# Two residual attention layers with group normalisation and relative-position terms

A Trainium2 kernel in raw Bass, and a series of changes to it. Each change is traced through the code, then its result is given.

The kernel runs `LAYERS * B` = 8 image passes, and in each pass the normalised activations are multiplied by weights that ACT and Pool split into a high part (`w_high`) and a low part (`w_low`). PE writes query, key and value tiles into the PSUM pairs `D(0)` to `D(3)`, of two banks each, and ACT and DVE evacuate them; relative-position products are copied into the query buffers between the query and key tiles. Twelve heads then run as six pairs: PE computes maximum tiles, scores and value products in the order of `ORDER`, ACT computes the exponentials, DVE takes maxima and low parts, and Pool splits operands and normalises. A projection, a residual add and the next image's group statistics close each pass. Each engine runs its own instruction stream, and counted semaphores order the engines, some of them started with free counts by DVE.

## The inputs

The reference program's inputs, by name, type and shape:

~~~text
x: float32 [4, 32, 32, 768]
L0_conv_Wqkv: float32 [768, 2304]
L0_conv_Wproj: float32 [768, 768]
L0_conv_bproj: float32 [768]
L0_conv_rel_pos_h: float32 [63, 64]
L0_conv_rel_pos_w: float32 [63, 64]
L1_conv_qkv_w: float32 [768, 2304]
L1_conv_qkv_b: float32 [2304]
L1_conv_proj_w: float32 [768, 768]
L1_conv_proj_b: float32 [768]
L1_conv_rel_pos_h: float32 [95, 64]
L1_conv_rel_pos_w: float32 [95, 64]
~~~

## The kernel

This version passes the check below. Parts that the changes do not touch are left out, as marked.

~~~python
from contextlib import ExitStack
import concourse.bass as bass
from concourse import mybir
F32 = mybir.dt.float32
F32R = mybir.dt.float32r
ALU = mybir.AluOpType
ACT = mybir.ActivationFunctionType
AX_X = mybir.AxisListType.X
P = 128
LAYERS, B, HW, C = 2, 4, 32, 768
S = HW * HW
HEADS, HD = 12, 64
PAIRS = HEADS // 2
CT = C // P
TT = S // P
GROUPS = 32
HALF = 512
WC = 256
QKV_CHUNKS, PROJ_CHUNKS = 3 * C // WC, C // WC
CHUNKS = QKV_CHUNKS + PROJ_CHUNKS
OFFS = 2 * HW - 1
SCALE = HD ** -0.5
EPS = 1e-5
STEPS = 8
AHEAD = 2
ORDER = ["SSV2V", "SSV3V", "SS4VV", "S5SVV", "6SSVV7", "SSVRV", "VVSS0", "SSVV1"]
TAKES = [[2], [3], [4], [5, 6], [7], [], [0], [1]]
RECIPS = 2 * 16 * (PAIRS - 1) + 16
V_PLACE = (0, 1, 2, 3, 0, 3)
ROW_AT = 5
def two_layers(nc, x, wqkv, wproj, qk_bias, v_bias, proj_bias, rel, code, ident, member, member_t,
               state):
    with ExitStack() as ctx:
        def sb(name, shape, dt=F32):
            return ctx.enter_context(nc.sbuf_tensor(name, shape, dt))
        def sem(name):
            return ctx.enter_context(nc.semaphore(name))
        sums_dram = nc.dram_tensor("sums_scratch", (LAYERS * B, HEADS, S), F32, kind="Internal").ap()
        recips_dram = nc.dram_tensor("recips_scratch", (LAYERS * B, HEADS, S), F32, kind="Internal").ap()
        qa = [sb("q_even", [P, CT, S]), sb("q_odd", [P, CT, S])]
        xT = qa[0]
# ... lines 42 to 70 left out
        by_col = [k32_flat[:, HW * 96:].rearrange("p (a n) -> p a n", n=P),
                  sumrow[:, :].rearrange("p (a n) -> p a n", n=P)]
        def windows(e, kind, first, count):
            base = tab[own[e], kind, first:first + 1]
            return bass.AP(tensor=base.tensor, offset=base.offset, ap=[list(base.ap[0]), [1, count], [1, HW]])
        R = sb("R", [P, 18 * S], F32R)
        def rtile(i):
            return R[:, i * S:(i + 1) * S]
# ... lines 79 to 83 left out
        xl = [rtile(4 + 2 * k) for k in range(CT)]
        def wsplit(slot, low):
            o = (0 if slot else 15 * S) + low * CT * WC
            return R[:, o:o + CT * WC].rearrange("p (k n) -> p k n", k=CT)
# ... lines 88 to 90 left out
        ps = ctx.enter_context(nc.psum_tensor("ps", [P, 8, HALF], F32))
        def D(i):
            return ps[:, 2 * i:2 * i + 2, :].rearrange("p a n -> p (a n)")
# ... lines 94 to 156 left out
        y_evac = sem("y_evac")
        stored = sem("stored")
        block = ctx.enter_context(nc.Block())
        def rel_out(op, ps, dst, r, base, on_act):
            at = 2 * (r % (HW // 2))
            by_row = r < HW // 2
            q = base + (0 if by_row else HW)
            grid = dst[q:q + HW, :, :].rearrange("p m (h w) -> p m h w", h=HW)
            if by_row:
                out = grid[:, :, at:at + 2, :].rearrange("p m a w -> p a m w")
            else:
                out = grid[:, :, :, at:at + 2].rearrange("p m h a -> p a m h")
            in_ = ps[q:q + HW, r % 8, 0:2 * CT * HW].rearrange("p (a m w) -> p a m w", a=2, m=CT)
            return op(out, in_, ACT.Copy) if on_act else op(out, in_)
        @block.sync
        def _(sp):
            for dst, src in ((idt, ident), (codes, code), (memb, member), (membt, member_t)):
                sp.dma_start(dst[tuple([slice(None)] * len(dst.shape))], src).then_inc(consts, 16)
            sp.dma_start(xin, x[0].rearrange("(t p) c -> p t c", p=P)).then_inc(x_loaded, 16)
            def load_chunk(n, layer, j):
                sp.wait_ge(ws_ready, CHUNKS * n + j + 1)
                sp.sem_inc(gate, 1)
                w, c0 = (wqkv, j * WC) if j < QKV_CHUNKS else (wproj, (j - QKV_CHUNKS) * WC)
                src = w[bass.ds(layer, 1), :, c0:c0 + WC].rearrange("a (k p) n -> p (a k) n", p=P)
                sp.dma_start(wraw[:, j % 2, :, :], src).then_inc(w_loaded[j % 2], 16)
# ... lines 182 to 184 left out
            with sp.Fori(0, LAYERS * B) as lb:
# ... lines 186 to 196 left out
                with sp.Fori(0, PAIRS - 1) as p:
                    for e in range(2):
# ... lines 199 to 201 left out
                        sp.dma_start(sums_dram[bass.ds(lb, 1), bass.ds(2 * p + e, 1), :].rearrange("a h s -> (a h) s"),
                                     sumrow[r:r + 1, :]).then_inc(sum_stored[e], 16)
                    for e in range(2):
                        sp.wait_ge(sum_stored[e], 16 * ((PAIRS - e) * lb + p) + 32)
                        sp.sem_inc(gate, 1)
                    sp.dma_start(rs[:, :], sums_dram[bass.ds(lb, 1), bass.ds(2 * p, 2)].rearrange("a h s -> (a h s)").rearrange("(p n) -> p n", p=P)).then_inc(rs_loaded, 16)
# ... lines 208 to 217 left out
                sp.sem_inc(gate, 1)
                sp.dma_start(sums_dram[bass.ds(lb, 1), h], sumrow[HD:HD + 1, :]).then_inc(sum_stored[0], 16)
                sp.wait_ge(sum_stored[0], 16 * PAIRS * (lb + 1) + 16)
                sp.sem_inc(gate, 1)
                sp.dma_start(rs[:, 0:S // P], sums_dram[bass.ds(lb, 1), h].rearrange("a s -> (a s)").rearrange("(p n) -> p n", p=P)).then_inc(rs_loaded, 16)
# ... lines 223 to 235 left out
            sp.wait_ge(stored, 16 * LAYERS * B + 16)
            sp.sem_inc(gate, 1)
        @block.tensor
        def _(pe):
            def three(out, a, b, first, last):
                pe.matmul(out, a[0], b[0], start=first, stop=False)
                pe.matmul(out, a[0], b[1], start=False, stop=False)
                return pe.matmul(out, a[1], b[0], start=False, stop=last)
            def transposed_weights_tile(slot, m, dst, image):
                cols = slice(m * P, (m + 1) * P)
                for half in range(2):
                    toks = slice(half * HALF, (half + 1) * HALF)
                    for k in range(CT):
                        if image is not None and half == 0:
                            pe.wait_ge(xs_ready, CT * image + k + 1)
                        last = three(dst[:, toks], (wsplit(slot, 0)[:, k, cols], wsplit(slot, 1)[:, k, cols]),
                                     (xh[k][:, toks], xl[k][:, toks]), k == 0, k == CT - 1)
                return last
            def token_group(slot, half, k, dst):
                for i in range(4):
                    toks = slice((4 * half + i) * P, (4 * half + i + 1) * P)
                    last = three(dst[:, i * WC:(i + 1) * WC], (xh[k][:, toks], xl[k][:, toks]),
                                 (wsplit(slot, 0)[:, k, :], wsplit(slot, 1)[:, k, :]),
                                 k == 0 and i % 2 == 0, k == CT - 1 and i % 2 == 1)
                return last
            def max_tile(e, n, j, first=False):
                if j == 0:
                    pe.wait_ge(qh_ready, n + 1)
                    pe.wait_ge(kh_ready, n + 1)
                    if not first:
                        pe.wait_ge(row_ready, n)
                elif not first:
                    pe.wait_ge(max_taken, STEPS * n + j)
                elif j >= 2:
                    pe.wait_ge(max_taken, STEPS * n + j - 1)
                dst = D(1) if first and j % 2 else D(2)
                for half in range(2):
                    ks = slice(half * HALF, (half + 1) * HALF)
                    last = pe.matmul(dst[:, ks], Qh[e][:, j * P:(j + 1) * P], Kh[e][:, ks], start=True, stop=True)
                last.then_inc(max_done, 1)
            def max_row(e, n):
                pe.wait_ge(max_taken, STEPS * (n + 1))
                pe.matmul(ps[0:TT, 4, 0:P], nmax[:, e, :], idt[:, :], start=True, stop=True).then_inc(row_done, 1)
            def scores(e, n, u, s, i, guarded=True):
                if i == 0 and u == 0:
                    pe.wait_ge(low_ready, 2 * (n + 1))
                    pe.wait_ge(q3_ready, n + 1)
                    pe.wait_ge(row_ready, n + 1)
                if i == 0 and guarded:
                    pe.wait_ge(probs_ready, 2 * s - 2)
                qs = slice(u // 4 * HALF, (u // 4 + 1) * HALF)
                kt = 2 * (u % 4) + i
                ks = slice(kt * P, (kt + 1) * P)
                out = D(u % 2)[:, i * HALF:(i + 1) * HALF]
                pe.matmul(out, K3[e][:, ks], Q3[e][:, qs], start=True, stop=False)
                pe.matmul(out, Kh[e][:, ks], Ql[e][:, qs], start=False, stop=False)
                last = pe.matmul(out, Kh[e][:, ks], Qh[e][:, qs], start=False, stop=True)
                if i == 1:
                    last.then_inc(sc_done, 1)
            def values(e, n, u, s, i):
# ... lines 296 to 309 left out
                if i == 1:
                    last.then_inc(pv_done, 1)
            def pair(g, last_pair):
                for t in range(2 * STEPS):
                    e, u = t // STEPS, t % STEPS
                    n, s = 2 * g + e, 2 * STEPS * g + t
                    ahead = 2 if u > ROW_AT else 1
                    parts = {"S": 0, "V": 0}
                    for what in ORDER[u]:
                        if what == "V":
                            values(e, n, u, s, parts["V"])
                        elif what == "S":
                            if not (last_pair and t + AHEAD >= 2 * STEPS):
                                scores((t + AHEAD) // STEPS % 2, 2 * g + (t + AHEAD) // STEPS, (t + AHEAD) % STEPS,
                                       s + AHEAD, parts["S"])
                        elif last_pair and e + ahead > 1:
                            continue
                        elif what == "R":
                            max_row(1 - e, n + 1)
                        else:
                            max_tile((e + ahead) % 2, n + ahead, int(what))
                        if what in parts:
                            parts[what] += 1
            def transposes(n, c, after_attention=True):
                if c == 0:
                    pe.wait_ge(x_loaded, 16 * (n + 1))
                if c == 1 and after_attention:
                    pe.wait_ge(out_taken, 2 * HEADS * n + 2)
                    pe.wait_ge(sum_taken, 2 * HEADS * n + 2)
                if c >= 2:
                    pe.wait_ge(xt_ready, CT * n + c - 1)
                for t in range(TT):
                    last = pe.transpose(D(2 + c % 2)[:, t * P:(t + 1) * P], xin[:, t, c * P:(c + 1) * P], idt[:, :])
                last.then_inc(tr_done, 1)
            def group_sums(n, value):
                if value == 0:
                    pe.wait_ge(xt_ready, CT * (n + 1))
                    pe.wait_ge(aggr_ready, CT * (n + 1))
                else:
                    pe.wait_ge(norm_dve, 7 * n + 5)
                for c in range(CT):
                    moving = cvar[:, c:c + 1] if value else mv[:, c, 0:1]
                    last = pe.matmul(ps[0:GROUPS, 4 + 2 * value, 0:1], memb[:, c, :], moving, start=(c == 0), stop=(c == CT - 1))
                last.then_inc(norm_pe, 1)
            def group_spread(n, value):
                if value == 0:
                    pe.wait_ge(norm_dve, 7 * n + 1)
                else:
                    pe.wait_ge(norm_pool, n + 1)
                for c in range(CT):
                    last = pe.matmul(ps[:, 5 + 2 * value, c:c + 1], membt[:, c, :], gstat[:, 2 * value:2 * value + 1], start=True, stop=True)
                last.then_inc(norm_pe, 1)
# ... lines 362 to 367 left out
            with pe.Fori(0, LAYERS * B) as lb:
                def qk_tile(m):
                    if m % 2 == 0:
                        pe.wait_ge(ws_ready, CHUNKS * lb + m // 2 + 3)
                    last = transposed_weights_tile(m // 2 % 2, m % 2, D(m % 4), lb if m == 0 else None)
                    last.then_inc(mt_done, 1)
                for m in range(CT):
                    if m < 2:
                        pe.wait_ge(y_evac, CT * lb + m + 1)
                    if m >= 4:
                        pe.wait_ge(mt_act, CT * lb + m - 3)
                        pe.wait_ge(mt_dve, 3 * CT * lb + 2 * (m - 3))
                    qk_tile(m)
                pe.wait_ge(mt_act, CT * (lb + 1))
                pe.wait_ge(mt_dve, 3 * CT * lb + 2 * CT)
                pe.wait_ge(tab_ready, 6 * (lb + 1))
                grid = qT.rearrange("p m (h w) -> p m h w", h=HW)
                for r in range(HW):
                    if r >= 8:
                        pe.wait_ge(rel_act, HW * lb + r - 7)
                        pe.wait_ge(rel_dve, HW * lb + r - 7)
                    for i in range(2):
                        at = 2 * (r % (HW // 2)) + i
                        back = HW - 1 - at
                        if r < HW // 2:
                            moving, table = grid[:, :, at, :], by_row[:, back, :]
                        else:
                            moving, table = grid[:, :, :, at], by_col[back // 24][:, back % 24, :]
                        M = table.shape[-1]
                        last = pe.matmul(ps[0:M, r % 8, i * CT * HW:(i + 1) * CT * HW].rearrange("p (m w) -> p m w", m=CT),
                                         table, moving, start=True, stop=True)
                    last.then_inc(rel_done, 1)
                pe.wait_ge(rel_act, HW * (lb + 1))
                pe.wait_ge(rel_dve, HW * (lb + 1))
                for m in range(CT, 2 * CT):
                    if m >= CT + 4:
                        pe.wait_ge(mt_dve, 3 * CT * lb + 2 * CT + m - CT - 3)
                    qk_tile(m)
                n0 = HEADS * lb
                pe.wait_ge(mt_dve, 3 * CT * (lb + 1))
                for j in range(CT, QKV_CHUNKS):
                    pe.wait_ge(ws_ready, CHUNKS * lb + j + 3)
                    for half in range(2):
                        d = 2 * (j - CT) + half
                        if d >= 4:
                            pe.wait_ge(v_evac, CT * lb + (1 if d == 4 else 4))
                        for k in range(CT):
                            last = token_group(j % 2, half, k, D(V_PLACE[d]))
                            if d == 5:
                                last.then_inc(v_dead, 1)
                            if d == 4 and k < 4:
                                if k == 0:
                                    pe.wait_ge(v_evac, CT * lb + 3)
                                max_tile(0, n0, 2 * k, first=True)
                                max_tile(0, n0, 2 * k + 1, first=True)
                            if d == 5 and k == 1:
                                max_row(0, n0)
                        if d < 5:
                            last.then_inc(v_done, 1)
                pe.wait_ge(fill_dve, 4 * lb + 2)
                for u in range(AHEAD):
                    for i in range(2):
                        scores(0, n0, u, None, i, guarded=False)
                for j in range(2):
                    max_tile(1, n0 + 1, j)
                pe.wait_ge(v_evac, CT * (lb + 1))
                pe.sem_inc(gate, 1)
                with pe.Fori(0, PAIRS - 1) as p:
                    pair(PAIRS * lb + p, False)
                pair(PAIRS * lb + PAIRS - 1, True)
                pe.wait_ge(probs_ready, 4 * STEPS * PAIRS * (lb + 1))
                n = lb + 1
                between = {(0, 1): lambda: transposes(n, 0), (0, 5): lambda: transposes(n, 1),
                           (1, 1): lambda: transposes(n, 2), (1, 3): lambda: transposes(n, 3),
                           (1, 5): lambda: transposes(n, 4), (2, 1): lambda: transposes(n, 5),
                           (2, 4): lambda: group_sums(n, 0), (3, 0): lambda: group_spread(n, 0),
                           (3, 2): lambda: group_sums(n, 1), (3, 5): lambda: group_spread(n, 1)}
                for d in range(CT):
                    j, half = QKV_CHUNKS + d // 2, d % 2
# ... lines 447 to 465 left out
        def _(act):
            def copy(out, in_):
                return act.activation(out, in_, ACT.Copy)
            def w_high(n, j):
                act.wait_ge(w_loaded[j % 2], 16 * (CHUNKS // 2 * n + j // 2 + 1))
                copy(wsplit(j % 2, 0), wraw[:, j % 2, :, :]).then_inc(wh_ready, 1)
            def x_out(n, c):
                act.wait_ge(tr_done, CT * n + c + 1)
                copy(xT[:, c, :], D(2 + c % 2)).then_inc(xt_ready, 1)
            def key_high(e, pr):
                copy(Kh[e][own[e], :], k32[own[e], bass.ds(pr, 1), :].rearrange("p a s -> p (a s)")).then_inc(kh_ready, 1)
            def query_copy(e, pr):
                copy(Q3[e][own[e], :], qa[e][own[e], bass.ds(pr, 1), :].rearrange("p a s -> p (a s)")).then_inc(q3_ready, 1)
            def split_v(e, pr):
                copy(V1[e][:, :, own[e]], v32[:, :, bass.ds(pr * P + e * HD, HD)]).then_inc(v1_ready, 1)
            def exps(u, s):
                act.wait_ge(sc_done, s + 1)
                act.wait_ge(lo_ready, s + 1)
                act.activation(p32[:, u % 2, :], D(u % 2), ACT.Exp).then_inc(probs_ready, 1)
                act.wait_ge(pv_done, s + 1)
                act.activation(Ph[u % 2], D(u % 2), ACT.Exp).then_inc(probs_ready, 1)
            def out_half(e, pr, s, half):
                act.wait_ge(pv_done, s + 3)
                copy(attn[own[e], bass.ds(pr, 1), half * HALF:(half + 1) * HALF].rearrange("p a s -> p (a s)"),
                     ps[own[e], 6 + half, :]).then_inc(out_taken, 1)
            def attn_high(c, toks=slice(None)):
                copy(xh[c][:, toks], attn[:, c, toks]).then_inc(ah_ready, 1)
            def x_high(n, k):
                act.wait_ge(xn_ready, CT * n + k + 1)
                copy(xh[k], xT[:, k, :]).then_inc(xh_ready, 1)
            def pair(lb, p, last_pair):
                g = PAIRS * lb + p
                for t in range(2 * STEPS):
                    e, u = t // STEPS, t % STEPS
                    n, s = 2 * g + e, 2 * STEPS * g + t
                    if not (last_pair and t + AHEAD >= 2 * STEPS):
                        exps((t + AHEAD) % STEPS, s + AHEAD)
                    if u % 4 == 3 and not (last_pair and e == 1):
                        out_half(e, p, s, u // 4)
                    if u == 1 and not (last_pair and e == 1):
                        act.wait_ge(pv_done, STEPS * n + 2)
                        split_v(1 - e, p + e)
                    if u == ROW_AT and not last_pair:
                        act.wait_ge(sc_done, STEPS * (n + 1))
                        key_high(e, p + 1)
                    if u == 2 and not (last_pair and e == 1):
                        act.wait_ge(sc_done, STEPS * n)
                        query_copy(1 - e, p + e)
                    if last_pair and t == 3:
                        act.wait_ge(q3_ready, HEADS * (lb + 1))
                        act.wait_ge(low_ready, 2 * HEADS * (lb + 1))
                        act.wait_ge(copied, 16)
                        act.dma_start(xin, state[bass.ds(lb + 1, 1)].rearrange("a (t p) c -> p (a t) c", p=P)).then_inc(x_loaded, 16)
                        act.wait_ge(v0_ready, HEADS * (lb + 1))
                        act.dma_start(resid[:, :, :], state[bass.ds(lb, 1)].rearrange("a (t p) c -> p (a t) c", p=P)).then_inc(resid_loaded, 16)
                    if last_pair and t == 7:
                        act.wait_ge(sc_done, STEPS * (n + 1))
                        act.wait_ge(an_ready, PAIRS * lb + 4)
                        attn_high(0)
                        w_high(lb, QKV_CHUNKS)
                    if last_pair and t == 9:
                        act.wait_ge(pv_done, STEPS * n + 2)
                        attn_high(1)
                    if last_pair and t in (14, 15):
                        act.wait_ge(sc_done, STEPS * (n + 1))
                        if t == 15:
                            act.wait_ge(an_ready, PAIRS * lb + 5)
                        attn_high(t - 12)
            for c in range(CT):
                x_out(0, c)
            w_high(0, 0)
            for k in range(CT):
                x_high(0, k)
            with act.Fori(0, LAYERS * B) as lb:
                act.wait_ge(y_dead, CT * lb + 1)
                w_high(lb, 1)
                act.wait_ge(small, 32 * (lb + 1))
                act.wait_ge(tab_zero, 2 * (lb + 1))
                for e, at_row, at_col in ((0, 64, 96), (1, 0, 32)):
                    for dst, at, first in ((by_row, at_row, 0), (by_col[0], at_col, 0), (by_col[1], at_col, 24)):
                        kind, count = int(dst is not by_row), dst.shape[1]
                        copy(dst[own[e], :, at:at + HW], windows(e, kind, first, count)).then_inc(tab_ready, 1)
                for m in range(CT):
                    act.wait_ge(mt_done, 2 * CT * lb + m + 1)
                    if m == 0:
                        act.wait_ge(stored, 16 * lb + 16)
                    act.activation(qT[:, m, :], D(m % 4), ACT.Identity, bias=qkb[:, m:m + 1]).then_inc(mt_act, 1)
                    if m % 2:
                        w_high(lb, m // 2 + 2)
                for r in range(HW):
                    act.wait_ge(rel_done, HW * lb + r + 1)
                    rel_out(act.activation, ps, qa[1], r, 0, True).then_inc(rel_act, 1)
                for m in range(CT + 1, 2 * CT, 2):
                    act.wait_ge(mt_done, 2 * CT * lb + m + 1)
# ... lines 560 to 576 left out
                attn_high(4)
                act.wait_ge(pv_done, 2 * STEPS * PAIRS * (lb + 1) + 2)
                act.wait_ge(an_ready, PAIRS * (lb + 1))
                act.wait_ge(out_taken, 2 * HEADS * (lb + 1) + 1)
# ... lines 581 to 598 left out
        def _(dve):
            for ring, free in ((ws_ready, 2), (lo_ready, 2), (pv_done, 2), (out_taken, 2), (sum_taken, 2),
                               (y_dead, 1), (y_evac, 2), (stored, 16), (sum_stored[0], 16), (sum_stored[1], 16)):
                dve.sem_inc(ring, free)
            def max_take(e, n, j, first=False):
                dve.wait_ge(max_done, STEPS * n + j + 1)
                dve.tensor_reduce(nmax[:, e, j:j + 1], D(1) if first and j % 2 else D(2), AX_X, ALU.max, negate=True).then_inc(max_taken, 1)
            def low(u, s):
                dve.wait_ge(probs_ready, 2 * (s + 1))
                dve.wait_ge(pv_done, s + 1)
                dve.tensor_tensor(Pl[u % 2], p32[:, u % 2, :], Ph[u % 2], ALU.subtract).then_inc(lo_ready, 1)
            def query_high(e, pr):
                dve.tensor_copy(Qh[e], qa[e][:, bass.ds(pr, 1), :].rearrange("p a s -> p (a s)")).then_inc(qh_ready, 1)
            def row(e, n):
                dve.wait_ge(row_done, n + 1)
                r = first_other[e]
                dve.tensor_tensor(Q3[e][r:r + TT, :].rearrange("p (t q) -> p t q", t=TT),
                                  ps[0:TT, 4:5, 0:P].to_broadcast([TT, TT, P]),
                                  codes[0:TT, :].rearrange("p (t q) -> p t q", t=TT), ALU.mult).then_inc(row_ready, 1)
            def sum_half(e, g, s, half):
                dve.wait_ge(pv_done, s + 3)
                if half == 0:
                    dve.wait_ge(sum_stored[e], 16 * g + 16)
                r = first_other[e]
                dve.tensor_copy(sumrow[r:r + 1, half * HALF:(half + 1) * HALF], ps[r:r + 1, 6 + half, :]).then_inc(sum_taken, 1)
            def invert_row(lb, a, b, last=False):
                e = 1
                half = a // HALF
                inverse = dve.reciprocal(sumrow[own[e], a:b], ps[other[e], 6 + half, a - half * HALF:b - half * HALF])
                if last:
                    inverse.then_inc(sum_taken, 1)
            def norm_half(lb, half):
                e = 1
                cols = slice(half * HALF, (half + 1) * HALF)
                dve.wait_ge(sum_taken, 2 * HEADS * (lb + 1) + half + 1)
                dve.tensor_tensor(attn[own[e], PAIRS - 1, cols], ps[own[e], 6 + half, :], sumrow[own[e], cols],
                                  ALU.mult).then_inc(out_taken, 1)
            def attn_low(lb, c, count, toks=slice(None)):
                dve.wait_ge(ah_ready, 7 * lb + count)
                dve.tensor_tensor(xl[c][:, toks], attn[:, c, toks], xh[c][:, toks], ALU.subtract).then_inc(al_dve, 1)
            def recips(lb, count, cols):
                dve.wait_ge(rs_loaded, 16 * (PAIRS * lb + count))
                dve.reciprocal(rs[:, cols], rs[:, cols]).then_inc(rs_ready, 1)
            def pair(lb, p, last_pair, first_pair=False):
                g = PAIRS * lb + p
                for t in range(2 * STEPS):
                    e, u = t // STEPS, t % STEPS
                    n, s = 2 * g + e, 2 * STEPS * g + t
                    if u == ROW_AT and e == 0 and first_pair:
                        dve.wait_ge(fill_done, 4 * lb + 1)
                    if u == ROW_AT and not (last_pair and e == 1):
                        row(1 - e, n + 1)
                    if u == ROW_AT and not last_pair:
                        dve.wait_ge(sc_done, STEPS * (n + 1))
                        query_high(e, p + 1)
                    ahead = 2 if u > ROW_AT else 1
                    if not (last_pair and e + ahead > 1):
                        for j in TAKES[u]:
                            max_take((e + ahead) % 2, n + ahead, j)
                    if last_pair and t in (12, 13):
                        if t == 12:
                            dve.wait_ge(pv_done, s + 2)
                            dve.wait_ge(sum_stored[0], 16 * PAIRS * (lb + 1) + 16)
                        for i in range(2):
                            a = (2 * (t - 12) + i) * HALF // 4
                            invert_row(lb, a, a + HALF // 4, last=a + HALF // 4 == HALF)
                    if u == 6 and not (last_pair and e == 1):
                        sum_half(e, (PAIRS - e) * lb + p, s - 3, 0)
                    if not (last_pair and t + AHEAD >= 2 * STEPS):
                        low((t + AHEAD) % STEPS, s + AHEAD)
                    if u == 7 and not (last_pair and e == 1):
                        sum_half(e, (PAIRS - e) * lb + p, s, 1)
                    if t == 4 and not first_pair:
                        recips(lb, p, slice(None))
                    if last_pair and t == 11:
                        recips(lb, PAIRS, slice(0, S // P))
                    if last_pair and t == 14:
                        norm_half(lb, 0)
                    if last_pair and t == 15:
                        attn_low(lb, 2, 3)
            def x_stats(n, c):
                dve.wait_ge(xt_ready, CT * n + c + 1)
                for half in range(2):
                    dve.bn_stats(stats[:, c, 6 * half:6 * half + 6], xT[:, c, half * HALF:(half + 1) * HALF]).then_inc(stat_ready, 1)
            def x_aggregate(n):
                dve.wait_ge(stat_ready, 2 * CT * (n + 1))
                dve.sem_inc(gate, 1)
                for c in range(CT):
                    dve.bn_aggr(mv[:, c, :], stats[:, c, :]).then_inc(aggr_ready, 1)
            def means_in(n):
                dve.wait_ge(norm_pe, 4 * n + 1)
                dve.tensor_copy(gstat[:, 0:1], ps[0:GROUPS, 4, 0:1]).then_inc(norm_dve, 1)
            def deviations(n):
                dve.wait_ge(norm_pe, 4 * n + 2)
                dve.tensor_copy(cmean[:, :], ps[:, 5, 0:CT]).then_inc(norm_dve, 1)
                dve.wait_ge(norm_dve, 7 * n + 2)
                dve.tensor_tensor(dev[:, :], mv[:, :, 0], cmean[:, :], ALU.subtract).then_inc(norm_dve, 1)
                dve.wait_ge(norm_dve, 7 * n + 3)
                dve.tensor_tensor(dev2[:, :], dev[:, :], dev[:, :], ALU.mult).then_inc(norm_dve, 1)
                dve.wait_ge(norm_dve, 7 * n + 4)
                dve.tensor_tensor(cvar[:, :], dev2[:, :], mv[:, :, 1], ALU.add).then_inc(norm_dve, 1)
            def variances_in(n):
                dve.wait_ge(norm_pe, 4 * n + 3)
                dve.tensor_scalar(gstat[:, 1:2], ps[0:GROUPS, 6, 0:1], EPS, None, ALU.add).then_inc(norm_dve, 1)
            def normalise(n):
                dve.wait_ge(norm_pe, 4 * n + 4)
                dve.tensor_copy(crstd[:, :], ps[:, 7, 0:CT]).then_inc(norm_dve, 1)
                dve.wait_ge(norm_dve, 7 * (n + 1))
                for c in range(CT):
                    dve.tensor_scalar(xT[:, c, :], xT[:, c, :], cmean[:, c:c + 1], crstd[:, c:c + 1],
                                      ALU.subtract, ALU.mult).then_inc(xn_ready, 1)
            def x_low(n, k):
                dve.wait_ge(xh_ready, CT * n + k + 1)
                dve.tensor_tensor(xl[k], xT[:, k, :], xh[k], ALU.subtract).then_inc(xs_ready, 1)
            def y_out(lb, d):
                if d < CT - 1:
                    dve.wait_ge(y_done, (CT - 1) * lb + d + 1)
                else:
                    dve.wait_ge(y_dead, CT * (lb + 1) + 1)
                t0, cols = d % 2 * 4, slice(d // 2 * WC, (d // 2 + 1) * WC)
                out = resid[:, t0:t0 + 4, cols]
                dve.tensor_tensor(out, D(d % 2).rearrange("p (t n) -> p t n", t=4), out, ALU.add).then_inc(y_evac, 1)
# ... lines 721 to 729 left out
            with dve.Fori(0, LAYERS * B) as lb:
                dve.wait_ge(small, 32 * (lb + 1))
                for m in range(CT):
                    dve.wait_ge(mt_act, CT * lb + m + 1)
                    if m == 0:
                        dve.wait_ge(xs_ready, CT * (lb + 1))
                    for e in range(2):
                        dve.tensor_scalar(qa[e][own[e], m, :], D(m % 4)[own[e], :], qkb[own[e], m:m + 1], None,
                                          ALU.add).then_inc(mt_dve, 1)
                for r in range(HW):
                    dve.wait_ge(rel_done, HW * lb + r + 1)
                    rel_out(dve.tensor_copy, ps, qa[0], r, HD, False).then_inc(rel_dve, 1)
                for m in range(CT):
                    dve.wait_ge(mt_done, 2 * CT * lb + CT + m + 1)
                    dve.tensor_scalar(k32[:, m, :], D((CT + m) % 4), qkb[:, CT + m:CT + m + 1], SCALE,
                                      ALU.add, ALU.mult).then_inc(mt_dve, 1)
                dve.wait_ge(rowb_loaded, 32 * lb + 16)
                def v_out(d):
                    if d < CT - 1:
                        dve.wait_ge(v_done, (CT - 1) * lb + d + 1)
                    else:
                        dve.wait_ge(v_dead, CT * (lb + 1))
                    t0, cols = d % 2 * 4, slice(d // 2 * WC, (d // 2 + 1) * WC)
                    bias = rowb[:, cols].rearrange("p (a n) -> p a n", a=1).to_broadcast([P, 4, WC])
                    dve.tensor_tensor(v32[:, t0:t0 + 4, cols], D(V_PLACE[d]).rearrange("p (t n) -> p t n", t=4), bias,
                                      ALU.add).then_inc(v_evac, 1)
# ... lines 756 to 764 left out
                def fill(tile, value):
                    dve.memset(tile.bitcast(F32), value).then_inc(fill_dve, 1)
                dve.wait_ge(v_dead, CT * lb + 1)
                fill(Q3[0][other[0], :], 0.0)
                dve.wait_ge(fill_dve, 4 * lb + 1)
                row(0, n0)
                fill(K3[0][other[0], :], 1.0)
                dve.wait_ge(v_dead, CT * lb + 2)
                fill(V1[0][:, :, other[0]], 1.0)
                fill(V0[0][:, :, other[0]], 0.0)
                dve.wait_ge(v_dead, CT * lb + 3)
                dve.tensor_copy(Kh[1][other[1], :], codes[HD:P, :]).then_inc(code_ready, 1)
                query_high(1, 0)
                v_out(5)
                max_take(1, n0 + 1, 0)
                low(0, 2 * STEPS * PAIRS * lb)
                max_take(1, n0 + 1, 1)
                low(1, 2 * STEPS * PAIRS * lb + 1)
                pair(lb, 0, False, first_pair=True)
                with dve.Fori(0, PAIRS - 2) as i:
                    pair(lb, i + 1, False)
                pair(lb, PAIRS - 1, True)
                attn_low(lb, 3, 4)
                dve.wait_ge(pv_done, 2 * STEPS * PAIRS * (lb + 1) + 2)
                attn_low(lb, 4, 5)
                attn_low(lb, 5, 6, slice(0, HALF))
                invert_row(lb, HALF, S, last=True)
                norm_half(lb, 1)
                n = lb + 1
                attn_low(lb, 5, 7, slice(HALF, S))
                x_stats(n, 0)
                dve.wait_ge(xb_ready, TT // 2 * (2 * lb + 1))
                y_out(lb, 0)
                for c in range(1, 4):
                    x_stats(n, c)
                dve.wait_ge(xb_ready, TT * (lb + 1))
                y_out(lb, 1)
                for c in range(4, CT):
                    x_stats(n, c)
# ... lines 804 to 815 left out
        def _(pool):
            pool.memset(gstat[:, 3:4], -0.5).then_inc(primed, 1)
            pool.wait_ge(primed, 1)
            def w_low(lb, j):
                pool.wait_ge(wh_ready, CHUNKS * lb + j + 1)
                pool.tensor_tensor(wsplit(j % 2, 1), wraw[:, j % 2, :, :], wsplit(j % 2, 0), ALU.subtract).then_inc(ws_ready, 1)
            def split_qk(e, pr, n, v_tiles=None):
                pool.wait_ge(qh_ready, n + 1)
                pool.tensor_tensor(Ql[e], qa[e][:, bass.ds(pr, 1), :].rearrange("p a s -> p (a s)"), Qh[e],
                                   ALU.subtract).then_inc(low_ready, 1)
                pool.wait_ge(kh_ready, n + 1)
                if v_tiles is not None:
                    pool.wait_ge(v_dead, v_tiles)
                pool.wait_ge(low_ready, 2 * n + 1)
                pool.tensor_tensor(K3[e][own[e], :], k32[own[e], bass.ds(pr, 1), :].rearrange("p a s -> p (a s)"),
                                   Kh[e][own[e], :], ALU.subtract).then_inc(low_ready, 1)
                pool.wait_ge(low_ready, 2 * (n + 1))
                pool.sem_inc(gate, 1)
            def split_v(e, pr, n):
                pool.wait_ge(v1_ready, n + 1)
                pool.tensor_tensor(V0[e][:, :, own[e]], v32[:, :, bass.ds(pr * P + e * HD, HD)], V1[e][:, :, own[e]],
                                   ALU.subtract).then_inc(v0_ready, 1)
            def inverse_deviation(n):
                pool.wait_ge(norm_dve, 7 * n + 6)
                pool.tensor_tensor(gstat[:, 2:3], gstat[:, 1:2], gstat[:, 3:4], ALU.pow).then_inc(norm_pool, 1)
                pool.wait_ge(norm_pool, n + 1)
                pool.sem_inc(gate, 1)
            def fill(tile, value):
                pool.memset(tile.bitcast(F32), value).then_inc(fill_done, 1)
            def normalise(lb, p):
                pool.wait_ge(recip_loaded, RECIPS * lb + 32 * (p + 1))
                pool.wait_ge(out_taken, 2 * HEADS * lb + 4 * (p + 1) + 2)
                tile = attn[:, bass.ds(p, 1), :].rearrange("p a s -> p (a s)")
                pool.tensor_tensor(tile, tile, recip[:, bass.ds(p, 1), :].rearrange("p a s -> p (a s)"), ALU.mult).then_inc(an_ready, 1)
            def attn_low(lb, c):
                pool.wait_ge(ah_ready, 7 * lb + c + 1)
                pool.tensor_tensor(xl[c], attn[:, c, :], xh[c], ALU.subtract).then_inc(al_pool, 1)
            def splits(lb, p, previous):
                for e in range(2):
                    n = HEADS * lb + 2 * p + e
                    split_v(1 - e, p + e, n + 1)
                    split_qk(e, p + 1, n + 2)
                    if previous is not None and e == 0:
                        normalise(lb, previous)
            w_low(0, 0)
            inverse_deviation(0)
            with pool.Fori(0, LAYERS * B) as lb:
                pool.wait_ge(y_dead, CT * lb + 1)
                pool.sem_inc(gate, 1)
                pool.memset(k32_flat, 0.0).then_inc(tab_zero, 1)
                pool.memset(sumrow[:, :], 0.0).then_inc(tab_zero, 1)
                for j in range(1, QKV_CHUNKS):
                    w_low(lb, j)
                n0 = HEADS * lb
                split_qk(0, 0, n0, CT * lb + 1)
                split_v(0, 0, n0)
                pool.wait_ge(v_dead, CT * (lb + 1))
                pool.sem_inc(gate, 1)
                fill(Q3[1][other[1], :], 0.0)
                fill(K3[1][other[1], :], 1.0)
                split_qk(1, 0, n0 + 1)
                fill(V1[1][:, :, other[1]], 1.0)
                fill(V0[1][:, :, other[1]], 0.0)
                splits(lb, 0, None)
                with pool.Fori(0, PAIRS - 2) as i:
                    splits(lb, i + 1, i)
                split_v(1, PAIRS - 1, n0 + HEADS - 1)
                normalise(lb, PAIRS - 2)
                for c in range(2):
                    attn_low(lb, c)
                w_low(lb, QKV_CHUNKS)
                pool.wait_ge(recip_loaded, RECIPS * (lb + 1))
# ... lines 888 to 898 left out
def kernel(x, L0_conv_Wqkv, L0_conv_Wproj, L0_conv_bproj, L0_conv_rel_pos_h, L0_conv_rel_pos_w,
# ... lines 900 to 903 left out
    def f(a):
        return np.asarray(a)
# ... lines 906 to 931 left out
    ins = [nc.dram_tensor(f"in_{k}", a.shape, mybir.dt.from_np(a.dtype), kind="ExternalInput").ap() for k, a in arrays.items()]
    out = nc.dram_tensor("state", ((LAYERS + 1) * B, S, C), F32, kind="ExternalOutput").ap()
# ... lines 934 to 937 left out
~~~

## The check

Each version is built for the chip and then run in the instruction-level simulator with its race detector on. The run must end, and the outputs must be finite and agree with the reference within bounds. A version can fail by a data race (a PSUM bank conflict among them), a semaphore race, a deadlock, NaN or inf, wrong values, a read of memory that it has not written, or a refusal by the build. The simulator fills memory that was never written with NaN and refuses most reads of bytes that still belong to an earlier tile.

## Change 1, to the kernel above

~~~diff
--- before.py
+++ after.py
@@ -26,6 +26,7 @@
 ORDER = ["SSV2V", "SSV3V", "SS4VV", "S5SVV", "6SSVV7", "SSVRV", "VVSS0", "SSVV1"]
 TAKES = [[2], [3], [4], [5, 6], [7], [], [0], [1]]
 RECIPS = 2 * 16 * (PAIRS - 1) + 16
+REL_BANKS = (0, 1, 2, 3, 6, 7)
 V_PLACE = (0, 1, 2, 3, 0, 3)
 ROW_AT = 5
 def two_layers(nc, x, wqkv, wproj, qk_bias, v_bias, proj_bias, rel, code, ident, member, member_t,
@@ -166,7 +167,7 @@
                 out = grid[:, :, at:at + 2, :].rearrange("p m a w -> p a m w")
             else:
                 out = grid[:, :, :, at:at + 2].rearrange("p m h a -> p a m h")
-            in_ = ps[q:q + HW, r % 8, 0:2 * CT * HW].rearrange("p (a m w) -> p a m w", a=2, m=CT)
+            in_ = ps[q:q + HW, REL_BANKS[r % len(REL_BANKS)], 0:2 * CT * HW].rearrange("p (a m w) -> p a m w", a=2, m=CT)
             return op(out, in_, ACT.Copy) if on_act else op(out, in_)
         @block.sync
         def _(sp):
@@ -378,14 +379,17 @@
                         pe.wait_ge(mt_act, CT * lb + m - 3)
                         pe.wait_ge(mt_dve, 3 * CT * lb + 2 * (m - 3))
                     qk_tile(m)
+                pe.wait_ge(mt_act, CT * lb + CT - 3)
+                pe.wait_ge(mt_dve, 3 * CT * lb + 2 * (CT - 3))
+                qk_tile(CT)
                 pe.wait_ge(mt_act, CT * (lb + 1))
                 pe.wait_ge(mt_dve, 3 * CT * lb + 2 * CT)
                 pe.wait_ge(tab_ready, 6 * (lb + 1))
                 grid = qT.rearrange("p m (h w) -> p m h w", h=HW)
                 for r in range(HW):
-                    if r >= 8:
-                        pe.wait_ge(rel_act, HW * lb + r - 7)
-                        pe.wait_ge(rel_dve, HW * lb + r - 7)
+                    if r >= len(REL_BANKS):
+                        pe.wait_ge(rel_act, HW * lb + r - len(REL_BANKS) + 1)
+                        pe.wait_ge(rel_dve, HW * lb + r - len(REL_BANKS) + 1)
                     for i in range(2):
                         at = 2 * (r % (HW // 2)) + i
                         back = HW - 1 - at
@@ -394,22 +398,23 @@
                         else:
                             moving, table = grid[:, :, :, at], by_col[back // 24][:, back % 24, :]
                         M = table.shape[-1]
-                        last = pe.matmul(ps[0:M, r % 8, i * CT * HW:(i + 1) * CT * HW].rearrange("p (m w) -> p m w", m=CT),
+                        last = pe.matmul(ps[0:M, REL_BANKS[r % len(REL_BANKS)], i * CT * HW:(i + 1) * CT * HW].rearrange("p (m w) -> p m w", m=CT),
                                          table, moving, start=True, stop=True)
                     last.then_inc(rel_done, 1)
                 pe.wait_ge(rel_act, HW * (lb + 1))
                 pe.wait_ge(rel_dve, HW * (lb + 1))
-                for m in range(CT, 2 * CT):
+                for m in range(CT + 1, 2 * CT):
                     if m >= CT + 4:
                         pe.wait_ge(mt_dve, 3 * CT * lb + 2 * CT + m - CT - 3)
                     qk_tile(m)
                 n0 = HEADS * lb
-                pe.wait_ge(mt_dve, 3 * CT * (lb + 1))
                 for j in range(CT, QKV_CHUNKS):
                     pe.wait_ge(ws_ready, CHUNKS * lb + j + 3)
                     for half in range(2):
                         d = 2 * (j - CT) + half
-                        if d >= 4:
+                        if d < 4:
+                            pe.wait_ge(mt_dve, 3 * CT * lb + 3 * CT - 3 + d)
+                        else:
                             pe.wait_ge(v_evac, CT * lb + (1 if d == 4 else 4))
                         for k in range(CT):
                             last = token_group(j % 2, half, k, D(V_PLACE[d]))
@@ -522,6 +527,7 @@
                         act.wait_ge(sc_done, STEPS * (n + 1))
                         act.wait_ge(an_ready, PAIRS * lb + 4)
                         attn_high(0)
+                    if last_pair and t == 10:
                         w_high(lb, QKV_CHUNKS)
                     if last_pair and t == 9:
                         act.wait_ge(pv_done, STEPS * n + 2)
@@ -655,13 +661,12 @@
                     if not (last_pair and e + ahead > 1):
                         for j in TAKES[u]:
                             max_take((e + ahead) % 2, n + ahead, j)
-                    if last_pair and t in (12, 13):
-                        if t == 12:
-                            dve.wait_ge(pv_done, s + 2)
-                            dve.wait_ge(sum_stored[0], 16 * PAIRS * (lb + 1) + 16)
+                    if last_pair and t == 12:
+                        dve.wait_ge(pv_done, s + 2)
+                        dve.wait_ge(sum_stored[0], 16 * PAIRS * (lb + 1) + 16)
                         for i in range(2):
-                            a = (2 * (t - 12) + i) * HALF // 4
-                            invert_row(lb, a, a + HALF // 4, last=a + HALF // 4 == HALF)
+                            a = i * HALF // 4
+                            invert_row(lb, a, a + HALF // 4)
                     if u == 6 and not (last_pair and e == 1):
                         sum_half(e, (PAIRS - e) * lb + p, s - 3, 0)
                     if not (last_pair and t + AHEAD >= 2 * STEPS):
@@ -672,7 +677,9 @@
                         recips(lb, p, slice(None))
                     if last_pair and t == 11:
                         recips(lb, PAIRS, slice(0, S // P))
-                    if last_pair and t == 14:
+                    if last_pair and t == 13:
+                        for i in range(2, 4):
+                            invert_row(lb, i * HALF // 4, (i + 1) * HALF // 4, last=i == 3)
                         norm_half(lb, 0)
                     if last_pair and t == 15:
                         attn_low(lb, 2, 3)
~~~

The change issues the first key tile before the relative-position matmuls, confines these to six banks, waits per value tile, and moves `w_high` and half of the `invert_row` calls later. Two things are to be checked: whether `D(2)` stays untouched from `qk_tile(CT)` until its evacuation into `k32`, and whether each `mt_dve` count awaited for `d < 4` covers the last key read of `D(V_PLACE[d])`.

`D(2)` is banks 4 and 5, and its last query tile is `m` = 2. The new waits ask `mt_act` for 3 and `mt_dve` for 6 in the image: one ACT read and two DVE reads for each of tiles 0 to 2. `qk_tile(CT)` then writes `D(6 % 4)`. The relative loop writes and reads only `REL_BANKS`, which omits 4 and 5. A bank returns after six rows, and `r - len(REL_BANKS) + 1` counts the evacuation of row `r - 6`. DVE copies `D(2)` into `k32` after `rel_done` for all 32 rows, so the table in `k32_flat` has been read by then. Tile 10 re-enters `D(2)` only at `mt_dve` `2 * CT + 1`, that copy.

Key tiles 0 to 5 lie in `D(2)`, `D(3)`, `D(0)`, `D(1)`, `D(2)`, `D(3)` and bring `mt_dve` to 13 through 18. The last reads of `D(0)` to `D(3)` are thus 15, 16, 17 and 18, and the wait `3 * CT - 3 + d` is 15 + `d`.

On ACT, `w_high` at `t == 10` still follows the `sc_done` wait of `t == 7`. `norm_half(lb, 0)`, now at `t == 13`, still follows the `pv_done` wait of `t == 12` and still waits for the `sum_taken` of the last `invert_row` before it.

Verdict: it passes the check.

Result: the version passed the check.

## Change 2, to the kernel above

~~~diff
--- before.py
+++ after.py
@@ -255,8 +255,7 @@
                 for i in range(4):
                     toks = slice((4 * half + i) * P, (4 * half + i + 1) * P)
                     last = three(dst[:, i * WC:(i + 1) * WC], (xh[k][:, toks], xl[k][:, toks]),
-                                 (wsplit(slot, 0)[:, k, :], wsplit(slot, 1)[:, k, :]),
-                                 k == 0 and i % 2 == 0, k == CT - 1 and i % 2 == 1)
+                                 (wsplit(slot, 0)[:, k, :], wsplit(slot, 1)[:, k, :]), k == 0, k == CT - 1)
                 return last
             def max_tile(e, n, j, first=False):
                 if j == 0:
@@ -424,7 +423,6 @@
                                 max_row(0, n0)
                         if d < 5:
                             last.then_inc(v_done, 1)
-                pe.wait_ge(fill_dve, 4 * lb + 2)
                 for u in range(AHEAD):
                     for i in range(2):
                         scores(0, n0, u, None, i, guarded=False)
@@ -533,9 +531,9 @@
                         attn_high(t - 12)
             for c in range(CT):
                 x_out(0, c)
-            w_high(0, 0)
             for k in range(CT):
                 x_high(0, k)
+            w_high(0, 0)
             with act.Fori(0, LAYERS * B) as lb:
                 act.wait_ge(y_dead, CT * lb + 1)
                 w_high(lb, 1)
@@ -785,9 +783,9 @@
                     pair(lb, i + 1, False)
                 pair(lb, PAIRS - 1, True)
                 attn_low(lb, 3, 4)
-                dve.wait_ge(pv_done, 2 * STEPS * PAIRS * (lb + 1) + 2)
                 attn_low(lb, 4, 5)
                 attn_low(lb, 5, 6, slice(0, HALF))
+                dve.wait_ge(pv_done, 2 * STEPS * PAIRS * (lb + 1) + 2)
                 invert_row(lb, HALF, S, last=True)
                 norm_half(lb, 1)
                 n = lb + 1
~~~

The change sets `start` at `k == 0` for every `i` in `token_group`, drops PE's `fill_dve` wait, issues `w_high(0, 0)` after `x_high`, and delays a `pv_done` wait. Two things are to be checked: whether both column groups of a bank keep their partial sums across `k`, and whether `xn_ready` can reach the counts `x_high` awaits before `w_high(0, 0)` increments `wh_ready`.

`token_group` puts four groups of `WC` = 256 fp32 columns into one `D(i)`, so `i` = 0 and 1 share a 2 KiB bank. At `k == 0` group 1 now starts after group 0. The Trainium skill (PSUM — Partial Sum Buffer) states that a starting matmul clears the written bits of its whole bank, so at `k` = 1 group 0 overwrites and its first term is lost. That fault lies in PE's image loop, behind `qk_tile(0)`, which waits for `xs_ready`.

`xs_ready` comes from `x_low`, which waits for `xh_ready` from `x_high`. ACT now meets `x_high(0, 0)` before `w_high(0, 0)`, and it needs `xn_ready` 1. DVE's `normalise(0)` supplies that after `norm_pe` 4. The fourth count is `group_spread(0, 1)`, which waits for `norm_pool` 1. Pool adds it in `inverse_deviation(0)`, behind `w_low(0, 0)`, which waits for `wh_ready` 1.

The copy that raises `wh_ready` is `w_high(0, 0)`, queued on ACT behind the blocked `x_high`. ACT waits on DVE, DVE on PE, PE on Pool and Pool on ACT. The dropped `fill_dve` wait and the delayed `pv_done` wait also lie in image loops and are not reached.

Verdict: it deadlocks.

Result: the version deadlocked.

~~~text
DeadlockException: Deadlock detected!
simulate(): machine quiescent with 50 timeline(s) still parked — deadlock:
  core 0 I-3045: parked on SemWait { wait: SyncWait { sync_type: semaphore, id: 119, ant_name: Some("xn_ready"), wait_mode: sem_ge_imm, wait_value: Some(1), wait_reg: None }, receive_overhead_ns: 8 }
  core 0 I-3047: parked on DeviceAcquire { device: Engine { engine: Activation, component: WAIT_STAGE }, role: OTHER, parts: DeviceParts { mask: 65535, mode: 0 } }
  core 0 I-3049: parked on DeviceAcquire { device: Engine { engine: Activation, component: WAIT_STAGE }, role: OTHER, parts: DeviceParts { mask: 65535, mode: 0 } }
  core 0 I-3051: parked on DeviceAcquire { device: Engine { engine: Activation, component: WAIT_STAGE }, role: OTHER, parts: DeviceParts { mask: 65535, mode: 0 } }
[cut]
~~~

## Change 3, to the kernel above

~~~diff
--- before.py
+++ after.py
@@ -655,13 +655,6 @@
                     if not (last_pair and e + ahead > 1):
                         for j in TAKES[u]:
                             max_take((e + ahead) % 2, n + ahead, j)
-                    if last_pair and t in (12, 13):
-                        if t == 12:
-                            dve.wait_ge(pv_done, s + 2)
-                            dve.wait_ge(sum_stored[0], 16 * PAIRS * (lb + 1) + 16)
-                        for i in range(2):
-                            a = (2 * (t - 12) + i) * HALF // 4
-                            invert_row(lb, a, a + HALF // 4, last=a + HALF // 4 == HALF)
                     if u == 6 and not (last_pair and e == 1):
                         sum_half(e, (PAIRS - e) * lb + p, s - 3, 0)
                     if not (last_pair and t + AHEAD >= 2 * STEPS):
@@ -672,10 +665,8 @@
                         recips(lb, p, slice(None))
                     if last_pair and t == 11:
                         recips(lb, PAIRS, slice(0, S // P))
-                    if last_pair and t == 14:
-                        norm_half(lb, 0)
-                    if last_pair and t == 15:
-                        attn_low(lb, 2, 3)
+                    if last_pair and t in (14, 15):
+                        attn_low(lb, t - 12, t - 11)
             def x_stats(n, c):
                 dve.wait_ge(xt_ready, CT * n + c + 1)
                 for half in range(2):
@@ -784,11 +775,11 @@
                 with dve.Fori(0, PAIRS - 2) as i:
                     pair(lb, i + 1, False)
                 pair(lb, PAIRS - 1, True)
-                attn_low(lb, 3, 4)
                 dve.wait_ge(pv_done, 2 * STEPS * PAIRS * (lb + 1) + 2)
                 attn_low(lb, 4, 5)
+                dve.wait_ge(sum_stored[0], 16 * PAIRS * (lb + 1) + 16)
+                norm_half(lb, 0)
                 attn_low(lb, 5, 6, slice(0, HALF))
-                invert_row(lb, HALF, S, last=True)
                 norm_half(lb, 1)
                 n = lb + 1
                 attn_low(lb, 5, 7, slice(HALF, S))
~~~

The change removes the `invert_row` calls, moves `norm_half(lb, 0)` after the last pair, and runs `attn_low` for tiles 2 and 3 at `t` 14 and 15. Two things are to be checked: whether `sum_taken` reaches the counts that `norm_half` awaits, and whether `sumrow[own[1], cols]` holds the reciprocals of the last head's sums when `norm_half` multiplies by it.

DVE starts `sum_taken` with 2 free counts. `sum_half` adds two per head except for the last pair's `e == 1`, so eleven heads add 22 in an image. The remaining two came from the `invert_row` calls with `last` true, which made 24, the stride `2 * HEADS` of the wait. In the first image the count now stops at 24.

`norm_half(lb, 0)` waits for `2 * HEADS * (lb + 1) + half + 1` = 25. DVE parks there, after `attn_low(lb, 4, 5)` and with `sum_stored[0]` satisfied. Behind it stand the `out_taken` increments of `norm_half` and the last two `attn_low` calls, which raise `al_dve`. ACT's `out_half` brings `out_taken` to 2 + 22 = 24, and ACT then waits for 25. In the printed code only DVE's own stream raises `sum_taken`, so nothing else releases it.

`sumrow[own[1], cols]` received its reciprocals from `invert_row`. Without it the buffer keeps Pool's zeros, the `by_col[1]` windows and the single rows of `sum_half`. Multiplying by those would give wrong values, but the wait precedes the `tensor_tensor`, so the stall is met first.

Verdict: it deadlocks.

Result: the version deadlocked.

~~~text
DeadlockException: Deadlock detected!
simulate(): machine quiescent with 33 timeline(s) still parked — deadlock:
  core 0 I-2553: parked on DeviceAcquire { device: Engine { engine: PE, component: WAIT_STAGE }, role: OTHER, parts: DeviceParts { mask: 65535, mode: 0 } }
  core 0 I-2553: parked on SemWait { wait: SyncWait { sync_type: semaphore, id: 160, ant_name: Some("al_dve"), wait_mode: sem_ge_reg, wait_value: None, wait_reg: Some("PE_tmp_2550") }, receive_overhead_ns: 29 }
  core 0 I-2554: parked on DeviceAcquire { device: Engine { engine: PE, component: WAIT_STAGE }, role: OTHER, parts: DeviceParts { mask: 65535, mode: 0 } }
  core 0 I-2555: parked on DeviceAcquire { device: Engine { engine: PE, component: WAIT_STAGE }, role: OTHER, parts: DeviceParts { mask: 65535, mode: 0 } }
[cut]
~~~

## Change 4, to the kernel above

This one passes the check and is taken as given; a later change starts from it.

~~~diff
--- before.py
+++ after.py
@@ -870,7 +870,6 @@
                 split_qk(0, 0, n0, CT * lb + 1)
                 split_v(0, 0, n0)
                 pool.wait_ge(v_dead, CT * (lb + 1))
-                pool.sem_inc(gate, 1)
                 fill(Q3[1][other[1], :], 0.0)
                 fill(K3[1][other[1], :], 1.0)
                 split_qk(1, 0, n0 + 1)
~~~

## Change 5, on top of change 4

~~~diff
--- before.py
+++ after.py
@@ -255,8 +255,7 @@
                 for i in range(4):
                     toks = slice((4 * half + i) * P, (4 * half + i + 1) * P)
                     last = three(dst[:, i * WC:(i + 1) * WC], (xh[k][:, toks], xl[k][:, toks]),
-                                 (wsplit(slot, 0)[:, k, :], wsplit(slot, 1)[:, k, :]),
-                                 k == 0 and i % 2 == 0, k == CT - 1 and i % 2 == 1)
+                                 (wsplit(slot, 0)[:, k, :], wsplit(slot, 1)[:, k, :]), k == 0, k == CT - 1)
                 return last
             def max_tile(e, n, j, first=False):
                 if j == 0:
@@ -431,7 +430,6 @@
                 for j in range(2):
                     max_tile(1, n0 + 1, j)
                 pe.wait_ge(v_evac, CT * (lb + 1))
-                pe.sem_inc(gate, 1)
                 with pe.Fori(0, PAIRS - 1) as p:
                     pair(PAIRS * lb + p, False)
                 pair(PAIRS * lb + PAIRS - 1, True)
@@ -533,9 +531,9 @@
                         attn_high(t - 12)
             for c in range(CT):
                 x_out(0, c)
-            w_high(0, 0)
             for k in range(CT):
                 x_high(0, k)
+            w_high(0, 0)
             with act.Fori(0, LAYERS * B) as lb:
                 act.wait_ge(y_dead, CT * lb + 1)
                 w_high(lb, 1)
@@ -785,9 +783,9 @@
                     pair(lb, i + 1, False)
                 pair(lb, PAIRS - 1, True)
                 attn_low(lb, 3, 4)
-                dve.wait_ge(pv_done, 2 * STEPS * PAIRS * (lb + 1) + 2)
                 attn_low(lb, 4, 5)
                 attn_low(lb, 5, 6, slice(0, HALF))
+                dve.wait_ge(pv_done, 2 * STEPS * PAIRS * (lb + 1) + 2)
                 invert_row(lb, HALF, S, last=True)
                 norm_half(lb, 1)
                 n = lb + 1
~~~

The change sets `start` at `k == 0` for every `i` in `token_group`, drops PE's `gate` increment before its pair loop, issues `w_high(0, 0)` after `x_high`, and delays a `pv_done` wait. Two things are to be checked: whether Pool can reach `inverse_deviation(0)` given `w_low(0, 0)`'s `wh_ready` wait, and whether each `start=True` matmul leaves the bank's other accumulation group intact.

After its `gstat` memset, Pool's stream has `w_low(0, 0)`, which waits for `wh_ready` 1, and only then `inverse_deviation(0)`. The copy that raises `wh_ready` is ACT's `w_high(0, 0)`, now placed after six `x_high` calls. The first of these waits for `xn_ready` 1.

`xn_ready` is raised by DVE's `normalise(0)`, which first waits for `norm_pe` 4. `group_sums` and `group_spread` add one count for each `value`. The fourth, `group_spread(0, 1)`, waits for `norm_pool` 1, the increment of `inverse_deviation(0)`. So Pool waits on ACT, ACT on DVE, DVE on PE at `norm_pe` 3, and PE on Pool, with `wh_ready` and `norm_pool` both 0. None can move.

In `token_group`, columns of `i` = 0 and 1 fill one 2 KiB bank. The Trainium skill (PSUM — Partial Sum Buffer) states that a starting matmul clears written bits over the whole bank, so group 1's start makes group 0 overwrite its `k` = 0 term at `k` = 1. That second fault is never reached: PE's image loop begins with `qk_tile(0)`, which needs `xs_ready` and through it `x_high`.

Verdict: it deadlocks.

Result: the version deadlocked.

~~~text
DeadlockException: Deadlock detected!
simulate(): machine quiescent with 50 timeline(s) still parked — deadlock:
  core 0 I-3049: parked on SemWait { wait: SyncWait { sync_type: semaphore, id: 119, ant_name: Some("xn_ready"), wait_mode: sem_ge_imm, wait_value: Some(1), wait_reg: None }, receive_overhead_ns: 8 }
  core 0 I-3051: parked on DeviceAcquire { device: Engine { engine: Activation, component: WAIT_STAGE }, role: OTHER, parts: DeviceParts { mask: 65535, mode: 0 } }
  core 0 I-3053: parked on DeviceAcquire { device: Engine { engine: Activation, component: WAIT_STAGE }, role: OTHER, parts: DeviceParts { mask: 65535, mode: 0 } }
  core 0 I-3055: parked on DeviceAcquire { device: Engine { engine: Activation, component: WAIT_STAGE }, role: OTHER, parts: DeviceParts { mask: 65535, mode: 0 } }
[cut]
~~~

## Change 6, on top of change 1

~~~diff
--- before.py
+++ after.py
@@ -24,7 +24,7 @@
 STEPS = 8
 AHEAD = 2
 ORDER = ["SSV2V", "SSV3V", "SS4VV", "S5SVV", "6SSVV7", "SSVRV", "VVSS0", "SSVV1"]
-TAKES = [[2], [3], [4], [5, 6], [7], [], [0], [1]]
+TAKES = [[2], [3], [4, 5], [6], [7], [], [0], [1]]
 RECIPS = 2 * 16 * (PAIRS - 1) + 16
 REL_BANKS = (0, 1, 2, 3, 6, 7)
 V_PLACE = (0, 1, 2, 3, 0, 3)
~~~

The change makes the Vector engine take maximum tile 5 at step `u == 2`, before that step's `low`, instead of at `u == 3` together with tile 6. Two things are to be checked: whether PE can reach `max_tile` 5 in `ORDER[3]` without the `low` now queued behind its take, and whether `max_taken` still counts tiles in the order in which `max_tile` reuses `D(2)`.

Let `s` be the tile of step `u == 2`. The `low` now behind take 5 is for tile `s + 2`, and it waits itself for `pv_done` `s + 3`: two free counts and value tiles 0 to `s`. Both `V` of `ORDER[2]` therefore precede it and cannot need it. The first `S` of `ORDER[3]` waits for `probs_ready` `2 * (s + 3) - 2`, the exponentials through tile `s + 1`. Those wait for `lo_ready` `s + 2`, two free counts and lows 0 to `s - 1`; DVE issued the low of `s + 1` at `u == 1`. Their `pv_done` `s + 2` needs values through `s - 1`. PE then reaches `5`, which awaits five takes of its head, and take 4 stands just before take 5 in `TAKES[2]`.

Read in sequence, `TAKES` is still 2, 3, 4, 5, 6, 7, 0, 1, with 0 and 1 belonging to the following head through `ahead` = 2. Each head is thus taken from 0 to 7. In `pair`, `max_tile` `j` from 1 on waits for `STEPS * n + j`, so take `j - 1` has read `D(2)` before tile `j` overwrites it; tile 0 waits for `row_ready` `n`, which comes after `max_row` has waited for all eight takes of the head before. PE and DVE skip the same tiles under `e + ahead > 1`.

Verdict: it passes the check.

Result: the version passed the check.
